# A change to a kernel

A Trainium2 kernel in raw Bass. Each change is traced through the code before it is run; then its result is given, and at the end why.

## The inputs

The reference program's inputs, by name, type and shape:

~~~text
r_dense_x: float32 [1024, 13]
r_discrete_x: int32 [1024, 26]
L0_rec_lin_emb: float32 [26, 100000, 1]
L0_rec_emb_W: float32 [26, 100000, 16]
L0_rec_dense_W: float32 [13, 1]
L0_rec_dense_b: float32 [1]
L0_rec_W1: float32 [429, 1024]
L0_rec_b1: float32 [1024]
L0_rec_bn1_g: float32 [1024]
L0_rec_bn1_b: float32 [1024]
L0_rec_W2: float32 [1024, 512]
L0_rec_b2: float32 [512]
L0_rec_bn2_g: float32 [512]
L0_rec_bn2_b: float32 [512]
L0_rec_W3: float32 [512, 256]
L0_rec_b3: float32 [256]
L0_rec_bn3_g: float32 [256]
L0_rec_bn3_b: float32 [256]
L0_rec_Wout: float32 [256, 1]
L0_rec_bout: float32 [1]
L0_rec_dense_proj: float32 [13, 16]
L0_rec_cin_W0: float32 [128, 39, 39]
L0_rec_cin_W1: float32 [128, 128, 39]
L0_rec_cin_W2: float32 [128, 128, 39]
L0_rec_cin_out_W: float32 [384, 1]
L0_rec_cin_out_b: float32 [1]
~~~

## The kernel

This version passes the check below.

~~~python
import concourse.bass as bass
from concourse import mybir
from contextlib import ExitStack
import math
P = 128
B = 1024
NS = 26
ND = 13
N = NS + ND
D = 16
V = 100000
F = 128
NT = B // P
NPAIR = NT // 2
DG = 4
NG = D // DG
CW = DG * P
NCH = 2 * NG
ROT = 21
RPT = 3
KT = ROT // RPT
KR = RPT * N
KQ = 2 * N
SLOT = N + 1
XR = 2 * SLOT + 1
EW = SLOT * D
DIN = NS * D + ND
H1, H2, H3 = 1024, 512, 256
K0, K1, K2, K3 = 4, H1 // P, H2 // P, H3 // P
KLAST = DIN - (K0 - 1) * P
PW = 2 * P
ROWS = [K1, K1, K1, K2, K2, K2, K3, K3, K3, K3]
AT = [sum(ROWS[:i]) for i in range(len(ROWS) + 1)]
NPRM = AT[-1]
WO = AT[9]
RSQ = 1.0 / math.sqrt(1.0 + 1e-5)
RING = 8
NW = 96
PLAN = {(c, 2): ("xt", c + 2) for c in range(NCH)} | {(c, 5): ("x3", c + 2) for c in range(NCH)}
PLAN |= {(c, 3): ("dn", (c + 2) // NG) for c in (NG - 2, 2 * NG - 2)}
PLAN |= {(3, 0): ("out", 1, 0), (3, 3): ("out", 1, 1), (3, 4): ("out", 1, 2), (3, 6): ("out", 1, 3),
         (4, 0): ("out", 1, 4), (4, 3): ("out", 1, 5), (4, 4): ("out", 1, 6), (4, 6): ("out", 1, 7),
         (5, 6): ("out", 2, 0), (6, 0): ("out", 2, 1), (6, 4): ("out", 2, 2), (6, 6): ("out", 2, 3),
         (7, 4): ("out", 3, 0), (7, 6): ("out", 3, 1)}
SPLITS = {(4, 2): (1, 0, K1 // 2), (5, 1): (1, K1 // 2, K1 // 2), (7, 1): (2, 0, K2)}
SW = N + ROT - 2
TB = 11
SELW = (KT + 1) * KR
def build(nc, dense_x, discrete_x, lin_emb, emb_W, dense_W, dense_b, W1, b1, g1, be1, W2, b2, g2, be2,
          W3, b3, g3, be3, Wout, bout, dense_proj, cin_W0, cin_W1, cin_W2, cin_out_W, cin_out_b,
          consts, out):
    fp32 = mybir.dt.float32
    fr = mybir.dt.float32r
    i32 = mybir.dt.int32
    ALU = mybir.AluOpType
    ACT = mybir.ActivationFunctionType
    AX = mybir.AxisListType
    emb_rows = emb_W.rearrange("f v d -> (f v) d")
    lin_rows = lin_emb.rearrange("f v d -> (f v) d")
    with ExitStack() as ctx:
        def sb(name, shape, dt=fp32):
            return ctx.enter_context(nc.sbuf_tensor(name, shape, dt))
        def pb(name, shape, dt=fp32):
            return ctx.enter_context(nc.psum_tensor(name, shape, dt))
        def sem(name):
            return ctx.enter_context(nc.semaphore(name))
        ident = sb("ident", [P, P])
        identr = sb("identr", [P, P], fr)
        sel = sb("sel", [XR, KT + 1, KR], fr)
        ones = sb("ones", [P, 1])
        cinw = sb("cinw", [P, 3])
        prm = sb("prm", [P, NPRM])
        scale = sb("scale", [P, K1 + K2 + K3])
        shift = sb("shift", [P, K1 + K2 + K3])
        scalars = sb("scalars", [P, 3])
        bias = sb("bias", [P, 1])
        proj = sb("proj", [P, ND, D])
        dW = sb("dW", [P, ND])
        Vx = sb("Vx", [P, NW])
        AH = sb("AH", [KR, KT, P], fr)
        AL = sb("AL", [KR, KT, P], fr)
        BH = sb("BH", [KR, KT, P], fr)
        BL = sb("BL", [KR, KT, P], fr)
        W1H = sb("W1H", [P, K0, H1], fr)
        W2H = sb("W2H", [P, K1, H2], fr)
        W3H = sb("W3H", [P, K2, H3], fr)
        with ExitStack() as early:
            d1raw, d2raw, d3raw = [early.enter_context(nc.sbuf_tensor(name, shape, fp32)) for name, shape in (
                ("d1raw", [P, K0, H1]), ("d2raw", [P, K1, H2]), ("d3raw", [P, K2, H3]))]
        W1L = sb("W1L", [P, K0, H1], fr)
        W2L = sb("W2L", [P, K1, H2], fr)
        W3L = sb("W3L", [P, K2, H3], fr)
        A0H = sb("A0H", [P, K0, PW], fr)
        A0L = sb("A0L", [P, K0, PW], fr)
        idx = sb("idx", [P, NT, NS], i32)
        idx_emb = sb("idx_emb", [P, 2, NS], i32)
        idx_lin = sb("idx_lin", [P, 2, NS], i32)
        dns = sb("dns", [P, NT, ND])
        L = sb("L", [P, 2, NS])
        lin = sb("lin", [P, NPAIR, 2, NS])
        dlin = sb("dlin", [P, NT, ND])
        E = [sb(f"E{p}", [P, EW]) for p in range(2)]
        EE = [sb(f"EE{p}", [P, D, XR], fr) for p in range(2)]
        XT = [sb(f"XT{p}", [XR, CW], fr) for p in range(2)]
        X3 = [sb(f"X3{p}", [KR, CW]) for p in range(2)]
        Q = [sb(f"Q{s}", [KR, CW]) for s in range(4)]
        A0 = sb("A0", [P, K0, P])
        lsum = sb("lsum", [P, NT])
        dsum = sb("dsum", [P, NT])
        base = sb("base", [P, NT])
        res = sb("res", [P, NT])
        with ExitStack() as early:
            def eb(name, shape, dt=fp32):
                return early.enter_context(nc.sbuf_tensor(name, shape, dt))
            cst = eb("cst", [XR, SELW])
            prm_rows = eb("prm_rows", [NPRM, P])
            byrow = eb("byrow", [P, N * (SW + 1)])
            bycol = eb("bycol", [P, N * (SW + 1)])
            rotw = eb("rotw", [P, ROT, N])
            w0raw = eb("w0raw", [P, N * N])
            w2col = eb("w2col", [P, NW])
        QH = [sb(f"QH{s}", [KR, CW], fr) for s in range(RING)]
        QL = [sb(f"QL{s}", [KR, CW], fr) for s in range(RING)]
        with ExitStack() as early:
            raw = eb("raw", [P, 2 * F * N])
        w2raw, w1raw = raw[:, 0:F * N], raw[:, F * N:2 * F * N]
        x1 = sb("x1", [P, CW])
        A1 = sb("A1", [P, K1, PW])
        A1H = sb("A1H", [P, K1, PW], fr)
        A1L = sb("A1L", [P, K1, PW], fr)
        A2, A2H, A2L = A1[:, 0:K2, :], A1H[:, 0:K2, :], A1L[:, 0:K2, :]
        A3 = sb("A3", [P, K3, NPAIR, PW])
        red = sb("red", [P, NT, P])
        redc = sb("redc", [P, P])
        psS = [pb(f"psS{s}", [P, 512]) for s in range(2)]
        psR = [pb(f"psR{s}", [P, 512]) for s in range(2)]
        psA = [pb(f"psA{s}", [P, 512]) for s in range(2)]
        psB = [pb(f"psB{s}", [P, 512]) for s in range(2)]
        idx_in = sem("idx_in")
        w2_in = sem("w2_in")
        w1_in = sem("w1_in")
        w0_in = sem("w0_in")
        cinw_in = sem("cinw_in")
        prm_in = sem("prm_in")
        id_in = sem("id_in")
        cst_in = sem("cst_in")
        small_in = sem("small_in")
        d1_in = sem("d1_in")
        d2_in = sem("d2_in")
        d3_in = sem("d3_in")
        emb_in = [sem(f"emb_in{p}") for p in range(2)]
        lin_in = sem("lin_in")
        out_st = sem("out_st")
        pool_step = sem("pool_step")
        pool_go = sem("pool_go")
        lin_done = sem("lin_done")
        ones_set = sem("ones_set")
        prm_ps = sem("prm_ps")
        prm_sb = sem("prm_sb")
        aff = sem("aff")
        aff_done = sem("aff_done")
        w2_col = sem("w2_col")
        v_ps = sem("v_ps")
        v_sb = sem("v_sb")
        t_ps = sem("t_ps")
        sq_done = sem("sq_done")
        rotw_done = sem("rotw_done")
        rt_ps = sem("rt_ps")
        rt_hi = sem("rt_hi")
        rt_lo = sem("rt_lo")
        sel_done = sem("sel_done")
        wh_done = sem("wh_done")
        wl_done = sem("wl_done")
        prod_done = sem("prod_done")
        hi_done = sem("hi_done")
        lo_done = sem("lo_done")
        st_full = sem("st_full")
        st_free = sem("st_free")
        rot_full = sem("rot_full")
        mul_done = sem("mul_done")
        qh_done = sem("qh_done")
        ql_done = sem("ql_done")
        acc_done = sem("acc_done")
        x1_done = sem("x1_done")
        xy_done = sem("xy_done")
        red_done = sem("red_done")
        tot_done = sem("tot_done")
        in_h = sem("in_h")
        in_l = sem("in_l")
        act_h = sem("act_h")
        act_l = sem("act_l")
        fin_ps = sem("fin_ps")
        fin_sb = sem("fin_sb")
        block = ctx.enter_context(nc.Block())
        jobs = [("xt", 0), ("dn", 0), ("x3", 0), ("xt", 1), ("x3", 1)]
        before = len(jobs)
        jobs += [PLAN[c, k] for c in range(NCH) for k in range(KT) if (c, k) in PLAN]
        job = {name: n for n, name in enumerate(jobs)}
        STP = len(jobs) - before
        last_jobs = [x for x in jobs if x[0] == "out" or x[1] < (NCH if x[0] != "dn" else 2)]
        last_job = {name: n for n, name in enumerate(last_jobs)}
        assert STP % 2 == 0
        assert all(job[kind, n + m] - STP <= job[kind, n]
                   for kind, n, m in (("xt", 0, NCH), ("xt", 1, NCH), ("x3", 0, NCH), ("x3", 1, NCH), ("dn", 0, 2)))
        def number(i, name):
            return (last_job if isinstance(i, int) and i == NPAIR - 1 else job)[name]
        def emptied(i, *name):
            return STP * i + number(i, name) + 1
        @block.sync
        def _(sp):
            sp.dma_start(idx[:, :, :], discrete_x.rearrange("(p t) f -> p t f", t=NT)).then_inc(idx_in, 16)
            sp.dma_start(w2raw, cin_W2.rearrange("g f m -> g (f m)")).then_inc(w2_in, 16)
            sp.dma_start(w0raw[:, :], cin_W0.rearrange("f m n -> f (m n)")).then_inc(w0_in, 16)
            sp.dma_start(ident[:, :], consts[:, SELW:SELW + P]).then_inc(id_in, 16)
            sp.dma_start(w1raw, cin_W1.rearrange("f c n -> f (c n)")).then_inc(w1_in, 16)
            sp.dma_start(cst[:, :], consts[0:XR, 0:SELW]).then_inc(cst_in, 16)
            sp.dma_start(dns[:, :, :], dense_x.rearrange("(p t) f -> p t f", t=NT)).then_inc(small_in, 16)
            sp.dma_start(proj[:, :, :].rearrange("p j d -> p (j d)"),
                         dense_proj.rearrange("j d -> (j d)").partition_broadcast(P)).then_inc(small_in, 16)
            sp.dma_start(d1raw[:, 0:K0 - 1, :],
                         W1[0:(K0 - 1) * P, :].rearrange("(k p) n -> p k n", p=P)).then_inc(d1_in, 16)
            sp.dma_start(d1raw[0:KLAST, K0 - 1, :], W1[(K0 - 1) * P:DIN, :]).then_inc(d1_in, 16)
            sp.dma_start(d2raw[:, :, :], W2.rearrange("(k p) n -> p k n", p=P)).then_inc(d2_in, 16)
            sp.dma_start(d3raw[:, :, :], W3.rearrange("(k p) n -> p k n", p=P)).then_inc(d3_in, 16)
            sp.dma_start(dW[:, :], dense_W.rearrange("j o -> (j o)").partition_broadcast(P)).then_inc(small_in, 16)
            for j, src in enumerate((dense_b, bout, cin_out_b)):
                sp.dma_start(scalars[:, j:j + 1], src.partition_broadcast(P)).then_inc(small_in, 16)
            sp.wait_ge(fin_sb, 1)
            sp.dma_start(out.rearrange("(p t) o -> p (t o)", t=NT), res[:, :]).then_inc(out_st, 16)
            sp.wait_ge(out_st, 16)
        @block.gpsimd
        def _(pool):
            def gather(dst, idx_col, rows, f, done):
                pool.indirect_dma_start(dst, None, rows, bass.IndirectOffsetOnAxis(ap=idx_col, axis=0),
                                        element_offset=f * V * rows.shape[1]).then_inc(done, 16)
            def gather_lin(dst):
                for p in range(2):
                    for f in range(NS):
                        gather(dst[:, p, f:f + 1], idx_lin[:, p, f:f + 1], lin_rows, f, lin_in)
            def gather_emb_next(i, copied):
                for p in range(2):
                    pool.wait_ge(emb_in[p], 16 * NS * i + 16 * NS)
                nc.gpsimd.tensor_copy(idx_emb[:, :, :], idx[:, bass.ds(2 * i + 2, 2), :]).then_inc(pool_step, 1)
                pool.wait_ge(pool_step, copied)
                for p in range(2):
                    pool.wait_ge(lo_done, 2 * i + p + 1)
                    pool.wait_ge(st_free, emptied(i, "dn", p))
                    pool.sem_inc(pool_go, 1)
                    for f in range(NS):
                        gather(E[p][:, f * D:(f + 1) * D], idx_emb[:, p, f:f + 1], emb_rows, f, emb_in[p])
            pool.wait_ge(idx_in, 16)
            nc.gpsimd.tensor_copy(idx_emb[:, :, :], idx[:, 0:2, :]).then_inc(pool_step, 1)
            nc.gpsimd.tensor_copy(idx_lin[:, :, :], idx[:, 0:2, :]).then_inc(pool_step, 1)
            pool.wait_ge(pool_step, 2)
            for p in range(2):
                for f in range(NS):
                    gather(E[p][:, f * D:(f + 1) * D], idx_emb[:, p, f:f + 1], emb_rows, f, emb_in[p])
            sub = nc.gpsimd.tensor_tensor
            pool.wait_ge(wh_done, 1)
            sub(W1L[:, 0:K0 - 1, :], d1raw[:, 0:K0 - 1, :], W1H[:, 0:K0 - 1, :].bitcast(fp32),
                ALU.subtract)
            sub(W1L[0:KLAST, K0 - 1, :], d1raw[0:KLAST, K0 - 1, :],
                W1H[0:KLAST, K0 - 1, :].bitcast(fp32), ALU.subtract).then_inc(wl_done, 1)
            pool.wait_ge(wh_done, 2)
            sub(W2L[:, :, :], d2raw[:, :, :], W2H[:, :, :].bitcast(fp32), ALU.subtract).then_inc(wl_done, 1)
            pool.wait_ge(wh_done, 3)
            sub(W3L[:, :, :], d3raw[:, :, :], W3H[:, :, :].bitcast(fp32), ALU.subtract).then_inc(wl_done, 1)
            gather_emb_next(0, 3)
            gather_lin(L)
            with pool.Fori(1, NPAIR - 1) as i:
                gather_emb_next(i, 3 * i + 1)
                pool.wait_ge(lin_in, 2 * 16 * NS * i)
                nc.gpsimd.tensor_copy(lin[:, bass.ds(i - 1, 1), :, :].rearrange("p a t f -> p (a t) f"),
                                      L[:, :, :]).then_inc(pool_step, 1)
                nc.gpsimd.tensor_copy(idx_lin[:, :, :], idx[:, bass.ds(2 * i, 2), :]).then_inc(pool_step, 1)
                pool.wait_ge(pool_step, 3 * i + 3)
                pool.sem_inc(pool_go, 1)
                gather_lin(L)
            pool.wait_ge(lin_in, 2 * 16 * NS * (NPAIR - 1))
            nc.gpsimd.tensor_copy(lin[:, NPAIR - 2, :, :], L[:, :, :]).then_inc(lin_done, 1)
            nc.gpsimd.tensor_copy(idx_lin[:, :, :], idx[:, 2 * NPAIR - 2:2 * NPAIR, :]).then_inc(pool_step, 1)
            pool.wait_ge(pool_step, 3 * (NPAIR - 1) + 1)
            gather_lin(lin[:, NPAIR - 1, :, :])
        def rt_bank(r):
            which, k = divmod(r, KT)
            ring = ([psR[0], psR[1], psS[0]], [psA[0], psB[0], psA[1], psB[1]])[which]
            return ring[k % len(ring)], r - len(ring) if k >= len(ring) else None
        @block.tensor
        def _(pe):
            mm = nc.tensor.matmul
            def rotations(which):
                pe.wait_ge(rotw_done, which + 1)
                for k in range(KT):
                    r = which * KT + k
                    bank, before = rt_bank(r)
                    if before is not None:
                        pe.wait_ge(rt_lo, before + 1)
                    nc.tensor.transpose(bank[0:KR, 0:P],
                                        rotw[:, RPT * k:RPT * k + RPT, :].rearrange("c r i -> c (r i)"),
                                        ident[:, :]).then_inc(rt_ps, 1)
            pe.wait_ge(w2_col, 1)
            pe.wait_ge(w2_in, 16)
            w2v = w2raw.rearrange("g (f m) -> g m f", m=N)
            for m in range(N):
                last = mm(psS[1][:, m:m + NW], w2v[:, m, :], w2col[:, :], start=True, stop=True)
            last.then_inc(v_ps, 1)
            pe.wait_ge(id_in, 16)
            rotations(0)
            pe.wait_ge(v_sb, 1)
            pe.wait_ge(w1_in, 16)
            w1v = w1raw.rearrange("f (c n) -> f n c", n=N)
            tb = [psA[0], psB[0], psA[1], psB[1]]
            for n in range(N):
                j = n % TB * SLOT
                last = mm(tb[n // TB][:, j:j + NW], w1v[:, n, :], Vx[:, :], start=True, stop=True)
                if (n + 1) % TB == 0 or n + 1 == N:
                    last.then_inc(t_ps, 1)
            pe.wait_ge(prm_in, 16 * len(ROWS))
            pe.wait_ge(rt_lo, KT)
            nc.tensor.transpose(psS[0][:, 0:NPRM], prm_rows[:, :], ident[0:NPRM, 0:NPRM]).then_inc(prm_ps, 1)
            def stage_bank(i, *name):
                n = number(i, name)
                if n >= 2:
                    pe.wait_ge(st_free, STP * i + n - 1)
                return psS[n % 2]
            def x_transpose(i, c):
                p, g = c // NG % 2, c % NG
                if g == 0:
                    pe.wait_ge(lo_done, 2 * i + c // NG + 1)
                ps = stage_bank(i, "xt", c)
                for d in range(DG):
                    last = mm(ps[0:XR, d * P:(d + 1) * P], EE[p][:, g * DG + d, :], identr[:, :],
                              start=True, stop=True)
                last.then_inc(st_full, 1)
            def dnn_transpose(i, t):
                ps = stage_bank(i, "dn", t)
                for k in range(K0):
                    last = nc.tensor.transpose(ps[:, k * P:(k + 1) * P], E[t % 2][:, k * P:(k + 1) * P], ident[:, :])
                last.then_inc(st_full, 1)
            def x_copies(i, c):
                pe.wait_ge(st_free, emptied(i, "xt", c))
                ps = stage_bank(i, "x3", c)
                mm(ps[0:KR, :], sel[:, KT, :], XT[c % 2][:, :], start=True, stop=True).then_inc(st_full, 1)
            def rotate(i, c, k):
                r = KT * c + k
                if k == 0:
                    pe.wait_ge(st_free, emptied(i, "xt", c))
                if r >= 2:
                    pe.wait_ge(mul_done, KT * NCH * i + r - 1)
                mm(psR[r % 2][0:KR, :], sel[:, k, :], XT[c % 2][:, :], start=True, stop=True).then_inc(rot_full, 1)
            def products(i, c, k):
                pe.wait_ge(ql_done, KT * (NCH * i + c) + k + 1)
                ka = KQ if k == KT - 1 else KR
                q = (KT * c + k) % RING
                h, l = QH[q][:, :], QL[q][:, :]
                first, lastk = k == 0, k == KT - 1
                mm(psA[c % 2][:, :], AH[0:ka, k, :], h[0:ka, :], start=first, stop=False)
                mm(psA[c % 2][:, :], AH[0:ka, k, :], l[0:ka, :], start=False, stop=False)
                mm(psA[c % 2][:, :], AL[0:ka, k, :], h[0:ka, :], start=False, stop=lastk)
                mm(psB[c % 2][:, :], BH[:, k, :], h, start=first, stop=False)
                mm(psB[c % 2][:, :], BH[:, k, :], l, start=False, stop=False)
                last = mm(psB[c % 2][:, :], BL[:, k, :], h, start=False, stop=lastk)
                if lastk:
                    last.then_inc(acc_done, 1)
            def outputs(i, n, m):
                kk = (K0, K1, K2)[n - 1]
                wh, wl, xh, xl = {1: (W1H, W1L, A0H, A0L), 2: (W2H, W2L, A1H, A1L), 3: (W3H, W3L, A2H, A2L)}[n]
                if m == 0:
                    pe.wait_ge(wl_done, n)
                    if n == 1:
                        pe.wait_ge(in_l, 2 * i + 2)
                    else:
                        pe.wait_ge(act_l, 3 * i + n)
                ps = stage_bank(i, "out", n, m)
                for k in range(kk):
                    rows = KLAST if n == 1 and k == K0 - 1 else P
                    w, v = wh[0:rows, k, m * P:(m + 1) * P], wl[0:rows, k, m * P:(m + 1) * P]
                    mm(ps[:, 0:PW], w, xh[0:rows, k, :], start=k == 0, stop=False)
                    mm(ps[:, 0:PW], w, xl[0:rows, k, :], start=False, stop=False)
                    last = mm(ps[:, 0:PW], v, xh[0:rows, k, :], start=False, stop=k == kk - 1)
                last.then_inc(st_full, 1)
            pe.wait_ge(sel_done, 2)
            pe.wait_ge(prm_sb, 1)
            x_transpose(0, 0)
            dnn_transpose(0, 0)
            x_copies(0, 0)
            x_transpose(0, 1)
            x_copies(0, 1)
            rotate(0, 0, 0)
            rotate(0, 0, 1)
            rotations(1)
            for k in range(2, KT):
                rotate(0, 0, k)
            pe.wait_ge(rt_lo, 2 * KT)
            run = {"xt": x_transpose, "dn": dnn_transpose, "x3": x_copies, "out": outputs}
            def pair(i, final):
                for c in range(NCH):
                    for k in range(KT):
                        if not (final and c + 1 == NCH):
                            rotate(i, c + 1, k)
                        products(i, c, k)
                        what, *which = PLAN.get((c, k), (None,))
                        if what == "out" or what and not (final and c + 2 >= NCH):
                            run[what](i, *which)
                        if final and c + 1 == NCH and k < NT - 2:
                            if k == 0:
                                pe.wait_ge(mul_done, KT * NT * NG)
                            logits(psR[0], k).then_inc(fin_ps, 1)
            def logits(bank, t):
                for k in range(K3):
                    mm(bank[:, t:t + 1], A3[:, k, t // 2, t % 2 * P:(t % 2 + 1) * P],
                       prm[:, WO + k:WO + k + 1], start=k == 0, stop=False)
                pe.wait_ge(tot_done, (t + 1) * (NG - 1))
                return mm(bank[:, t:t + 1], red[:, t, :], ones[:, :], start=False, stop=True)
            with pe.Fori(0, NPAIR - 1) as i:
                pair(i, False)
            pair(NPAIR - 1, True)
            pe.wait_ge(st_free, emptied(NPAIR - 1, "out", 3, K3 - 1))
            for t in (NT - 2, NT - 1):
                logits(psR[1], t).then_inc(fin_ps, 1)
        @block.scalar
        def _(act):
            for m in (2, 1, 0):
                act.dma_start(cinw[:, m:m + 1], cin_out_W[m * P:(m + 1) * P, :]).then_inc(cinw_in, 16)
            rows = [b1, g1, be1, b2, g2, be2, b3, g3, be3]
            for j, src in enumerate(rows):
                act.dma_start(prm_rows[AT[j]:AT[j + 1], :], src.rearrange("(m p) -> m p", p=P)).then_inc(prm_in, 16)
            act.dma_start(prm_rows[WO:WO + K3, :], Wout.rearrange("(m p) o -> m (p o)", p=P)).then_inc(prm_in, 16)
            copy = nc.scalar.copy
            act.wait_ge(ones_set, 1)
            act.wait_ge(cinw_in, 48)
            copy(w2col[:, 0:1], cinw[:, 2:3]).then_inc(w2_col, 1)
            copy(Vx[:, N:SLOT], cinw[:, 1:2])
            rows_of = byrow[:, 0:N * SW].rearrange("c (m n) -> c m n", n=SW)
            cols_of = bycol[:, 0:N * SW].rearrange("c (m n) -> c m n", n=SW)
            def square(src, n0):
                n = src.shape[1]
                turned = src.rearrange("c n m -> c m n")
                copy(rows_of[:, n0:n0 + n, 0:N], src)
                copy(rows_of[:, n0:n0 + n, N:SW], src[:, :, 0:SW - N])
                last = copy(cols_of[:, :, n0:n0 + n], turned)
                w = min(n, SW - N - n0)
                if w > 0:
                    last = copy(cols_of[:, :, N + n0:N + n0 + w], turned[:, :, 0:w])
                return last
            def high_rotations(which):
                for r in range(which * KT, (which + 1) * KT):
                    act.wait_ge(rt_ps, r + 1)
                    copy((AH, BH)[which][:, r % KT, :], rt_bank(r)[0][0:KR, 0:P]).then_inc(rt_hi, 1)
            act.wait_ge(w0_in, 16)
            square(w0raw[:, :].rearrange("c (n m) -> c n m", m=N), 0).then_inc(sq_done, 1)
            act.wait_ge(id_in, 16)
            copy(identr[:, :], ident[:, :]).then_inc(sel_done, 1)
            act.wait_ge(v_ps, 1)
            copy(Vx[:, 0:N], psS[1][:, 0:N]).then_inc(v_sb, 1)
            high_rotations(0)
            act.wait_ge(cst_in, 16)
            copy(sel[:, :, :].rearrange("r k m -> r (k m)"), cst[:, :]).then_inc(sel_done, 1)
            act.wait_ge(rotw_done, 1)
            for j, ps in enumerate([psA[0], psB[0], psA[1], psB[1]]):
                n = min(TB, N - j * TB)
                act.wait_ge(t_ps, j + 1)
                bank = ps[:, 0:n * SLOT].rearrange("c (n m) -> c n m", m=SLOT)
                copy(rotw[:, ROT - 1, j * TB:j * TB + n], bank[:, :, N])
                last = square(bank[:, :, 0:N], j * TB)
            last.then_inc(sq_done, 1)
            act.wait_ge(prm_ps, 1)
            copy(prm[:, :], psS[0][:, 0:NPRM]).then_inc(prm_sb, 1)
            def high_weights(layer):
                if layer == 1:
                    act.wait_ge(d1_in, 32)
                    copy(W1H[:, 0:K0 - 1, :], d1raw[:, 0:K0 - 1, :])
                    copy(W1H[0:KLAST, K0 - 1, :], d1raw[0:KLAST, K0 - 1, :]).then_inc(wh_done, 1)
                elif layer == 2:
                    act.wait_ge(d2_in, 16)
                    copy(W2H[:, :, :], d2raw[:, :, :]).then_inc(wh_done, 1)
                else:
                    act.wait_ge(d3_in, 16)
                    copy(W3H[:, :, :], d3raw[:, :, :]).then_inc(wh_done, 1)
            def full(i, *name):
                n = number(i, name)
                act.wait_ge(st_full, STP * i + n + 1)
                return psS[n % 2]
            def split_high(i, t):
                p = t % 2
                act.wait_ge(emb_in[p], 16 * NS * (i + t // 2 + 1))
                act.wait_ge(prod_done, 2 * i + t + 1)
                nc.scalar.copy(EE[p][:, :, 0:SLOT],
                               E[p][:, :].rearrange("b (n d) -> b d n", d=D)).then_inc(hi_done, 1)
            def round_high(i, c, k):
                r = KT * c + k
                act.wait_ge(mul_done, KT * NCH * i + r + 1)
                copy(QH[r % RING][:, :], Q[r % 4][:, :]).then_inc(qh_done, 1)
            def empty_xt(i, c):
                copy(XT[c % 2][:, :], full(i, "xt", c)[0:XR, :]).then_inc(st_free, 1)
            def empty_x3(i, c):
                copy(X3[c % 2][:, :], full(i, "x3", c)[0:KR, :]).then_inc(st_free, 1)
            def empty_dnn(i, t):
                ps = full(i, "dn", t)
                if t:
                    act.wait_ge(in_l, 2 * i + t)
                copy(A0[:, :, :].rearrange("a k b -> a (k b)"), ps[:, :]).then_inc(st_free, 1)
            def high_dnn_input(i, t):
                p = t % 2
                act.wait_ge(st_free, emptied(i, "dn", t))
                copy(A0H[:, :, p * P:(p + 1) * P], A0[:, :, :]).then_inc(in_h, 1)
            def relu(i, n, m):
                o = (0, K1, K1 + K2)[n - 1] + m
                if n == 3:
                    dst = A3[:, m, bass.ds(i, 1), :].rearrange("c a b -> c (a b)")
                else:
                    dst = (A1, A2)[n - 1][:, m, :]
                nc.scalar.activation(dst, full(i, "out", n, m)[:, 0:PW], ACT.Relu, bias=shift[:, o:o + 1],
                                     scale=scale[:, o:o + 1]).then_inc(st_free, 1)
            def high_activations(i, n, m0, mt):
                act.wait_ge(st_free, emptied(i, "out", n, m0 + mt - 1))
                src, dst = ((A1, A1H), (A2, A2H))[n - 1]
                copy(dst[:, m0:m0 + mt, :], src[:, m0:m0 + mt, :]).then_inc(act_h, 1)
            run = {"xt": empty_xt, "dn": empty_dnn, "x3": empty_x3, "out": relu}
            act.wait_ge(ones_set, 2)
            split_high(0, 0)
            empty_xt(0, 0)
            empty_dnn(0, 0)
            empty_x3(0, 0)
            empty_xt(0, 1)
            empty_x3(0, 1)
            round_high(0, 0, 0)
            round_high(0, 0, 1)
            high_rotations(1)
            for k in range(2, KT):
                round_high(0, 0, k)
                if k == 2:
                    high_dnn_input(0, 0)
            for layer in (1, 2, 3):
                high_weights(layer)
            act.wait_ge(aff_done, 1)
            def pair(i, final):
                def empty(c, k):
                    what, *which = PLAN.get((c, k), (None,))
                    if what == "out" or what and not (final and c + 2 >= NCH):
                        run[what](i, *which)
                for c in range(NCH):
                    for k in range(KT):
                        if not (final and c + 1 == NCH):
                            round_high(i, c + 1, k)
                        if k == 1 and c + 3 in (NG, 2 * NG) and not (final and c + 3 == 2 * NG):
                            split_high(i, (c + 3) // NG)
                        if k:
                            empty(c, k - 1)
                        if (c, k) in SPLITS:
                            high_activations(i, *SPLITS[c, k])
                        if k == 5 and PLAN.get((c, 3), ("",))[0] == "dn" and not (final and c + 2 >= NCH):
                            high_dnn_input(i, (c + 2) // NG)
                    act.wait_ge(acc_done, NCH * i + c + 1)
                    if final and c + 1 == NCH:
                        act.wait_ge(red_done, NCH * i + c)
                    copy(x1[:, :], psA[c % 2][:, :]).then_inc(x1_done, 1)
                    empty(c, KT - 1)
            with act.Fori(0, NPAIR - 1) as i:
                pair(i, False)
            pair(NPAIR - 1, True)
        @block.vector
        def _(dve):
            tt = nc.vector.tensor_tensor
            nc.vector.memset(w2col[:, :], 0.0)
            nc.vector.memset(Vx[:, :], 0.0)
            nc.vector.memset(ones[:, :], 1.0).then_inc(ones_set, 1)
            dve.wait_ge(ones_set, 1)
            for p in range(2):
                nc.vector.memset(E[p][:, DIN:SLOT * D - ND * D], 0.0)
                last = nc.vector.tensor_copy(EE[p][:, :, XR - 1:XR], ones[:, :].rearrange("p (a b) -> p a b", a=1).broadcast_to([P, D, 1]))
            last.then_inc(ones_set, 1)
            rows_of = byrow[:, :].rearrange("c (i j) -> c j i", i=N)
            cols_of = bycol[:, :].rearrange("c (i j) -> c j i", i=N)
            def rotations(which):
                dve.wait_ge(sq_done, which + 1)
                nc.vector.tensor_copy(rotw[:, 0, :], rows_of[:, 0, :])
                tt(rotw[:, 1:ROT - 1, :], rows_of[:, 1:ROT - 1, :], cols_of[:, 1:ROT - 1, :],
                   ALU.add).then_inc(rotw_done, 1)
            def low_rotations(which):
                lo, hi = ((AL, AH), (BL, BH))[which]
                for r in range(which * KT, (which + 1) * KT):
                    dve.wait_ge(rt_hi, r + 1)
                    tt(lo[:, r % KT, :], rt_bank(r)[0][0:KR, 0:P], hi[:, r % KT, :].bitcast(fp32),
                       ALU.subtract).then_inc(rt_lo, 1)
            nc.vector.memset(rotw[:, ROT - 1, :], 0.0)
            rotations(0)
            low_rotations(0)
            def dense_parts(i, t):
                p = t % 2
                x = dns[:, bass.ds(2 * i + t, 1), :].rearrange("b a j -> b (a j)")
                nc.vector.tensor_copy(E[p][:, NS * D:DIN], x)
                tt(E[p][:, (NS + 1) * D:].rearrange("b (j d) -> b j d", d=D),
                   dns[:, bass.ds(2 * i + t, 1), :].rearrange("b a j -> b j a").broadcast_to([P, ND, D]),
                   proj[:, :, :], ALU.mult).then_inc(prod_done, 1)
            def split_low(i, t):
                p = t % 2
                dve.wait_ge(hi_done, 2 * i + t + 1)
                tt(EE[p][:, :, SLOT:2 * SLOT], E[p][:, :].rearrange("b (n d) -> b d n", d=D),
                   EE[p][:, :, 0:SLOT].bitcast(fp32), ALU.subtract).then_inc(lo_done, 1)
            def multiply(i, c, k):
                r = KT * c + k
                if k == 0:
                    dve.wait_ge(st_free, emptied(i, "x3", c))
                if r >= 4:
                    dve.wait_ge(ql_done, KT * NCH * i + r - 3)
                dve.wait_ge(rot_full, KT * NCH * i + r + 1)
                tt(Q[r % 4][:, :], psR[r % 2][0:KR, :], X3[c % 2][:, :], ALU.mult).then_inc(mul_done, 1)
            def subtract(i, c, k):
                r = KT * c + k
                dve.wait_ge(qh_done, KT * NCH * i + r + 1)
                tt(QL[r % RING][:, :], Q[r % 4][:, :], QH[r % RING][:, :].bitcast(fp32),
                   ALU.subtract).then_inc(ql_done, 1)
            def chunk_products(i, c, between):
                for k in range(KT):
                    if k:
                        multiply(i, c, k)
                    if k:
                        subtract(i, c, k - 1)
                    between(k)
                subtract(i, c, KT - 1)
            def chunk_sum(i, c):
                dve.wait_ge(x1_done, NCH * i + c + 1)
                nc.vector.scalar_tensor_tensor(x1[:, :], psB[c % 2][:, :], cinw[:, 0:1], x1[:, :],
                                               ALU.add, ALU.mult).then_inc(xy_done, 1)
                dve.wait_ge(xy_done, NCH * i + c + 1)
                total = red[:, bass.ds(2 * i + c // NG, 1), :].rearrange("c a b -> c (a b)")
                part = total if c % NG == 0 else redc[:, :]
                nc.vector.tensor_reduce(part, x1[:, :].rearrange("c (d b) -> c b d", d=DG), AX.X,
                                        ALU.add).then_inc(red_done, 1)
                if c % NG:
                    dve.wait_ge(red_done, NCH * i + c + 1)
                    tt(total, total, redc[:, :], ALU.add).then_inc(tot_done, 1)
            def low_dnn_input(i, t):
                dve.wait_ge(in_h, 2 * i + t + 1)
                s = slice(t % 2 * P, (t % 2 + 1) * P)
                tt(A0L[:, :, s], A0[:, :, :], A0H[:, :, s].bitcast(fp32), ALU.subtract).then_inc(in_l, 1)
            def low_activations(i, piece, n, m0, mt):
                dve.wait_ge(act_h, 3 * i + piece + 1)
                x, h, l = ((A1, A1H, A1L), (A2, A2H, A2L))[n - 1]
                tt(l[:, m0:m0 + mt, :], x[:, m0:m0 + mt, :], h[:, m0:m0 + mt, :].bitcast(fp32),
                   ALU.subtract).then_inc(act_l, 1)
            dve.wait_ge(small_in, 6 * 16)
            dense_parts(0, 0)
            split_low(0, 0)
            rotations(1)
            multiply(0, 0, 0)
            multiply(0, 0, 1)
            subtract(0, 0, 0)
            low_rotations(1)
            for k in range(2, KT):
                multiply(0, 0, k)
                subtract(0, 0, k - 1)
                if k == 3:
                    low_dnn_input(0, 0)
            subtract(0, 0, KT - 1)
            dve.wait_ge(prm_sb, 1)
            o = 0
            steps = 0
            for l, m in enumerate((K1, K2, K3)):
                nc.vector.tensor_scalar(scale[:, o:o + m], prm[:, AT[3 * l + 1]:AT[3 * l + 2]], RSQ, None,
                                        ALU.mult).then_inc(aff, 1)
                dve.wait_ge(aff, steps + 1)
                tt(shift[:, o:o + m], prm[:, AT[3 * l]:AT[3 * l + 1]], scale[:, o:o + m], ALU.mult).then_inc(aff, 1)
                dve.wait_ge(aff, steps + 2)
                last = tt(shift[:, o:o + m], shift[:, o:o + m], prm[:, AT[3 * l + 2]:AT[3 * l + 3]], ALU.add)
                last.then_inc(aff_done if l == 2 else aff, 1)
                steps += 3 if l < 2 else 2
                o += m
            def pair(i, final):
                for c in range(NCH):
                    t = (c + 3) // NG
                    def between(k):
                        if c + 3 in (NG, 2 * NG) and not (final and t == 2):
                            if k == 0:
                                dense_parts(i, t)
                            if k == 2:
                                split_low(i, t)
                        if (c, k) in SPLITS:
                            low_activations(i, list(SPLITS).index((c, k)), *SPLITS[c, k])
                        if k == 6 and PLAN.get((c, 3), ("",))[0] == "dn" and not (final and c + 2 >= NCH):
                            low_dnn_input(i, (c + 2) // NG)
                    if final and c + 1 == NCH:
                        for k in range(KT):
                            between(k)
                    else:
                        chunk_products(i, c + 1, between)
                    if not (final and c + 2 >= NCH):
                        multiply(i, c + 2, 0)
                    chunk_sum(i, c)
            multiply(0, 1, 0)
            with dve.Fori(0, NPAIR - 1) as i:
                pair(i, False)
            pair(NPAIR - 1, True)
            dve.wait_ge(lin_done, 1)
            dve.wait_ge(lin_in, 2 * 16 * NS * NPAIR)
            nc.vector.tensor_reduce(lsum[:, :], lin[:, :, :, :].rearrange("b q t f -> b (q t) f"), AX.X,
                                    ALU.add).then_inc(aff, 1)
            tt(dlin[:, :, :], dns[:, :, :], dW[:, :].rearrange("b (a j) -> b a j", a=1).broadcast_to([P, NT, ND]),
               ALU.mult).then_inc(aff, 1)
            nc.vector.tensor_reduce(bias[:, :], scalars[:, :], AX.X, ALU.add).then_inc(aff, 1)
            dve.wait_ge(aff, steps + 3)
            nc.vector.tensor_reduce(dsum[:, :], dlin[:, :, :], AX.X, ALU.add).then_inc(aff, 1)
            dve.wait_ge(aff, steps + 4)
            nc.vector.scalar_tensor_tensor(base[:, :], lsum[:, :], bias[:, 0:1], dsum[:, :], ALU.add,
                                           ALU.add).then_inc(aff, 1)
            dve.wait_ge(aff, steps + 5)
            dve.wait_ge(fin_ps, NT - 2)
            tt(res[:, 0:NT - 2], psR[0][:, 0:NT - 2], base[:, 0:NT - 2], ALU.add)
            dve.wait_ge(fin_ps, NT)
            tt(res[:, NT - 2:NT], psR[1][:, NT - 2:NT], base[:, NT - 2:NT], ALU.add).then_inc(fin_sb, 1)
def _consts():
    import numpy as np
    c = np.zeros((P, SELW + P), np.float32)
    slot = [f if f < NS else f + 1 for f in range(N)]
    for k in range(KT + 1):
        for j in range(RPT):
            for i in range(N):
                col = k * KR + j * N + i
                rot = RPT * k + j
                if k < KT and rot == ROT - 1:
                    c[XR - 1, col] = 1.0
                    continue
                f = slot[(i + rot) % N] if k < KT else slot[i]
                c[f, col] = c[SLOT + f, col] = 1.0
    c[:, SELW:] = np.eye(P, dtype=np.float32)
    return c
_INS = ["r_dense_x", "r_discrete_x"] + ["L0_rec_" + n for n in (
    "lin_emb", "emb_W", "dense_W", "dense_b", "W1", "b1", "bn1_g", "bn1_b", "W2", "b2", "bn2_g", "bn2_b",
    "W3", "b3", "bn3_g", "bn3_b", "Wout", "bout", "dense_proj", "cin_W0", "cin_W1", "cin_W2",
    "cin_out_W", "cin_out_b")]
def kernel(**inputs):
    import numpy as _np
    import concourse.bacc as _bacc
    from concourse import mybir as _mybir
    from concourse.bass_utils import run_bass_kernel_spmd as _run
    nc = _bacc.Bacc("TRN2", target_bir_lowering=False, num_devices=1)
    arrays, args = {}, []
    for name in _INS + ["consts"]:
        a = _consts() if name == "consts" else _np.ascontiguousarray(inputs[name])
        arrays[f"in_{name}"] = a
        args.append(nc.dram_tensor(f"in_{name}", a.shape, _mybir.dt.from_np(a.dtype), kind="ExternalInput").ap())
    args.append(nc.dram_tensor("out_0", (B, 1), _mybir.dt.float32, kind="ExternalOutput").ap())
    build(nc, *args)
    r = _run(nc, [arrays], core_ids=[0])
    return r.results[0]["out_0"]
~~~

## The check

Each version is built for the chip and then run in the instruction-level simulator with its race detector on. The run must end, and the outputs must be finite and agree with the reference within bounds. A version can fail by a data race, a semaphore race, a deadlock, NaN or inf, wrong values, a read of memory that it has not written, or a refusal by the build. The simulator fills memory that was never written with NaN and refuses most reads of bytes that still belong to an earlier tile. The race detector takes semaphore waits and drains, with what follows from them, as order. Queue order serves between TensorE's matmuls and transposes, except in the row-tile case below; on another engine it does not order a compute instruction's write after an earlier compute instruction's read, whatever the distance. It also counts as data races, when nothing orders them, two engines on one PSUM bank and 32-partition quadrant, reads included; two matmuls from different row tiles of one tiling mode into one bank and quadrant; and two Pool instructions in which different Q7 cores both read or both write the same 16 partitions, the cores being counted from each operand's start partition. A wait on an engine's compute instruction covers its earlier compute instructions. Most reads of SBUF or PSUM bytes last written under another tensor's name are refused, padding included.

## Change 1, to the kernel above

~~~diff
--- before.py
+++ after.py
@@ -34,7 +34,9 @@
 NPRM = AT[-1]
 WO = AT[9]
 RSQ = 1.0 / math.sqrt(1.0 + 1e-5)
-RING = 8
+LA = 4
+RING = 7
+assert RING > LA and (NCH * KT) % RING == 0
 NW = 96
 PLAN = {(c, 2): ("xt", c + 2) for c in range(NCH)} | {(c, 5): ("x3", c + 2) for c in range(NCH)}
 PLAN |= {(c, 3): ("dn", (c + 2) // NG) for c in (NG - 2, 2 * NG - 2)}
@@ -66,6 +68,7 @@
             return ctx.enter_context(nc.semaphore(name))
         ident = sb("ident", [P, P])
         identr = sb("identr", [P, P], fr)
+        cst = sb("cst", [XR, SELW])
         sel = sb("sel", [XR, KT + 1, KR], fr)
         ones = sb("ones", [P, 1])
         cinw = sb("cinw", [P, 3])
@@ -76,6 +79,7 @@
         bias = sb("bias", [P, 1])
         proj = sb("proj", [P, ND, D])
         dW = sb("dW", [P, ND])
+        w2col = sb("w2col", [P, NW])
         Vx = sb("Vx", [P, NW])
         AH = sb("AH", [KR, KT, P], fr)
         AL = sb("AL", [KR, KT, P], fr)
@@ -112,13 +116,11 @@
         with ExitStack() as early:
             def eb(name, shape, dt=fp32):
                 return early.enter_context(nc.sbuf_tensor(name, shape, dt))
-            cst = eb("cst", [XR, SELW])
             prm_rows = eb("prm_rows", [NPRM, P])
             byrow = eb("byrow", [P, N * (SW + 1)])
             bycol = eb("bycol", [P, N * (SW + 1)])
             rotw = eb("rotw", [P, ROT, N])
             w0raw = eb("w0raw", [P, N * N])
-            w2col = eb("w2col", [P, NW])
         QH = [sb(f"QH{s}", [KR, CW], fr) for s in range(RING)]
         QL = [sb(f"QL{s}", [KR, CW], fr) for s in range(RING)]
         with ExitStack() as early:
@@ -288,9 +290,9 @@
         @block.tensor
         def _(pe):
             mm = nc.tensor.matmul
-            def rotations(which):
+            def rotations(which, tiles):
                 pe.wait_ge(rotw_done, which + 1)
-                for k in range(KT):
+                for k in tiles:
                     r = which * KT + k
                     bank, before = rt_bank(r)
                     if before is not None:
@@ -305,7 +307,7 @@
                 last = mm(psS[1][:, m:m + NW], w2v[:, m, :], w2col[:, :], start=True, stop=True)
             last.then_inc(v_ps, 1)
             pe.wait_ge(id_in, 16)
-            rotations(0)
+            rotations(0, range(KT))
             pe.wait_ge(v_sb, 1)
             pe.wait_ge(w1_in, 16)
             w1v = w1raw.rearrange("f (c n) -> f n c", n=N)
@@ -383,29 +385,33 @@
             pe.wait_ge(prm_sb, 1)
             x_transpose(0, 0)
             dnn_transpose(0, 0)
+            rotations(1, range(4))
             x_copies(0, 0)
-            x_transpose(0, 1)
-            x_copies(0, 1)
             rotate(0, 0, 0)
             rotate(0, 0, 1)
-            rotations(1)
-            for k in range(2, KT):
+            rotations(1, range(4, KT))
+            x_transpose(0, 1)
+            rotate(0, 0, 2)
+            x_copies(0, 1)
+            for k in range(3, LA):
                 rotate(0, 0, k)
             pe.wait_ge(rt_lo, 2 * KT)
             run = {"xt": x_transpose, "dn": dnn_transpose, "x3": x_copies, "out": outputs}
             def pair(i, final):
                 for c in range(NCH):
                     for k in range(KT):
-                        if not (final and c + 1 == NCH):
-                            rotate(i, c + 1, k)
+                        ahead = KT * c + k + LA
+                        if not (final and ahead >= KT * NCH):
+                            rotate(i, *divmod(ahead, KT))
                         products(i, c, k)
                         what, *which = PLAN.get((c, k), (None,))
                         if what == "out" or what and not (final and c + 2 >= NCH):
                             run[what](i, *which)
-                        if final and c + 1 == NCH and k < NT - 2:
-                            if k == 0:
+                        if final and c + 1 == NCH and KT - LA <= k < KT - 1:
+                            if k == KT - LA:
                                 pe.wait_ge(mul_done, KT * NT * NG)
-                            logits(psR[0], k).then_inc(fin_ps, 1)
+                            for t in (2 * (k - KT + LA), 2 * (k - KT + LA) + 1):
+                                logits(psR[0], t).then_inc(fin_ps, 1)
             def logits(bank, t):
                 for k in range(K3):
                     mm(bank[:, t:t + 1], A3[:, k, t // 2, t % 2 * P:(t % 2 + 1) * P],
@@ -443,19 +449,34 @@
                 if w > 0:
                     last = copy(cols_of[:, :, N + n0:N + n0 + w], turned[:, :, 0:w])
                 return last
-            def high_rotations(which):
-                for r in range(which * KT, (which + 1) * KT):
+            def high_rotations(which, tiles):
+                for r in (which * KT + k for k in tiles):
                     act.wait_ge(rt_ps, r + 1)
                     copy((AH, BH)[which][:, r % KT, :], rt_bank(r)[0][0:KR, 0:P]).then_inc(rt_hi, 1)
+            def high_weights(layer, k, m):
+                raw, high, tiles, loaded, by = {1: (d1raw, W1H, K0, d1_in, 32), 2: (d2raw, W2H, K1, d2_in, 16),
+                                                3: (d3raw, W3H, K2, d3_in, 16)}[layer]
+                rows = KLAST if layer == 1 and k == K0 - 1 else P
+                act.wait_ge(loaded, by)
+                last = copy(high[0:rows, k:k + m, :], raw[0:rows, k:k + m, :])
+                if k + m == tiles:
+                    last.then_inc(wh_done, 1)
+            def split_high(i, t):
+                p = t % 2
+                act.wait_ge(emb_in[p], 16 * NS * (i + t // 2 + 1))
+                act.wait_ge(prod_done, 2 * i + t + 1)
+                nc.scalar.copy(EE[p][:, :, 0:SLOT],
+                               E[p][:, :].rearrange("b (n d) -> b d n", d=D)).then_inc(hi_done, 1)
             act.wait_ge(w0_in, 16)
             square(w0raw[:, :].rearrange("c (n m) -> c n m", m=N), 0).then_inc(sq_done, 1)
             act.wait_ge(id_in, 16)
             copy(identr[:, :], ident[:, :]).then_inc(sel_done, 1)
             act.wait_ge(v_ps, 1)
             copy(Vx[:, 0:N], psS[1][:, 0:N]).then_inc(v_sb, 1)
-            high_rotations(0)
+            high_rotations(0, range(KT))
             act.wait_ge(cst_in, 16)
             copy(sel[:, :, :].rearrange("r k m -> r (k m)"), cst[:, :]).then_inc(sel_done, 1)
+            high_weights(1, 0, 1)
             act.wait_ge(rotw_done, 1)
             for j, ps in enumerate([psA[0], psB[0], psA[1], psB[1]]):
                 n = min(TB, N - j * TB)
@@ -463,30 +484,18 @@
                 bank = ps[:, 0:n * SLOT].rearrange("c (n m) -> c n m", m=SLOT)
                 copy(rotw[:, ROT - 1, j * TB:j * TB + n], bank[:, :, N])
                 last = square(bank[:, :, 0:N], j * TB)
+                if j == 0:
+                    high_weights(1, 1, 1)
+                elif j == 1:
+                    act.wait_ge(ones_set, 2)
+                    split_high(0, 0)
             last.then_inc(sq_done, 1)
             act.wait_ge(prm_ps, 1)
             copy(prm[:, :], psS[0][:, 0:NPRM]).then_inc(prm_sb, 1)
-            def high_weights(layer):
-                if layer == 1:
-                    act.wait_ge(d1_in, 32)
-                    copy(W1H[:, 0:K0 - 1, :], d1raw[:, 0:K0 - 1, :])
-                    copy(W1H[0:KLAST, K0 - 1, :], d1raw[0:KLAST, K0 - 1, :]).then_inc(wh_done, 1)
-                elif layer == 2:
-                    act.wait_ge(d2_in, 16)
-                    copy(W2H[:, :, :], d2raw[:, :, :]).then_inc(wh_done, 1)
-                else:
-                    act.wait_ge(d3_in, 16)
-                    copy(W3H[:, :, :], d3raw[:, :, :]).then_inc(wh_done, 1)
             def full(i, *name):
                 n = number(i, name)
                 act.wait_ge(st_full, STP * i + n + 1)
                 return psS[n % 2]
-            def split_high(i, t):
-                p = t % 2
-                act.wait_ge(emb_in[p], 16 * NS * (i + t // 2 + 1))
-                act.wait_ge(prod_done, 2 * i + t + 1)
-                nc.scalar.copy(EE[p][:, :, 0:SLOT],
-                               E[p][:, :].rearrange("b (n d) -> b d n", d=D)).then_inc(hi_done, 1)
             def round_high(i, c, k):
                 r = KT * c + k
                 act.wait_ge(mul_done, KT * NCH * i + r + 1)
@@ -517,22 +526,22 @@
                 src, dst = ((A1, A1H), (A2, A2H))[n - 1]
                 copy(dst[:, m0:m0 + mt, :], src[:, m0:m0 + mt, :]).then_inc(act_h, 1)
             run = {"xt": empty_xt, "dn": empty_dnn, "x3": empty_x3, "out": relu}
-            act.wait_ge(ones_set, 2)
-            split_high(0, 0)
             empty_xt(0, 0)
             empty_dnn(0, 0)
+            high_rotations(1, range(4))
             empty_x3(0, 0)
+            high_rotations(1, range(4, KT))
+            round_high(0, 0, 0)
             empty_xt(0, 1)
+            round_high(0, 0, 1)
             empty_x3(0, 1)
-            round_high(0, 0, 0)
-            round_high(0, 0, 1)
-            high_rotations(1)
-            for k in range(2, KT):
+            high_dnn_input(0, 0)
+            high_weights(1, 2, 1)
+            for k in range(2, LA):
                 round_high(0, 0, k)
-                if k == 2:
-                    high_dnn_input(0, 0)
-            for layer in (1, 2, 3):
-                high_weights(layer)
+                high_weights(1, 3, 1) if k == 2 else high_weights(2, 0, 4)
+            high_weights(2, 4, 4)
+            high_weights(3, 0, 4)
             act.wait_ge(aff_done, 1)
             def pair(i, final):
                 def empty(c, k):
@@ -541,8 +550,9 @@
                         run[what](i, *which)
                 for c in range(NCH):
                     for k in range(KT):
-                        if not (final and c + 1 == NCH):
-                            round_high(i, c + 1, k)
+                        ahead = KT * c + k + LA
+                        if not (final and ahead >= KT * NCH):
+                            round_high(i, *divmod(ahead, KT))
                         if k == 1 and c + 3 in (NG, 2 * NG) and not (final and c + 3 == 2 * NG):
                             split_high(i, (c + 3) // NG)
                         if k:
@@ -552,8 +562,6 @@
                         if k == 5 and PLAN.get((c, 3), ("",))[0] == "dn" and not (final and c + 2 >= NCH):
                             high_dnn_input(i, (c + 2) // NG)
                     act.wait_ge(acc_done, NCH * i + c + 1)
-                    if final and c + 1 == NCH:
-                        act.wait_ge(red_done, NCH * i + c)
                     copy(x1[:, :], psA[c % 2][:, :]).then_inc(x1_done, 1)
                     empty(c, KT - 1)
             with act.Fori(0, NPAIR - 1) as i:
@@ -577,15 +585,15 @@
                 nc.vector.tensor_copy(rotw[:, 0, :], rows_of[:, 0, :])
                 tt(rotw[:, 1:ROT - 1, :], rows_of[:, 1:ROT - 1, :], cols_of[:, 1:ROT - 1, :],
                    ALU.add).then_inc(rotw_done, 1)
-            def low_rotations(which):
+            def low_rotations(which, tiles):
                 lo, hi = ((AL, AH), (BL, BH))[which]
-                for r in range(which * KT, (which + 1) * KT):
+                for r in (which * KT + k for k in tiles):
                     dve.wait_ge(rt_hi, r + 1)
                     tt(lo[:, r % KT, :], rt_bank(r)[0][0:KR, 0:P], hi[:, r % KT, :].bitcast(fp32),
                        ALU.subtract).then_inc(rt_lo, 1)
             nc.vector.memset(rotw[:, ROT - 1, :], 0.0)
             rotations(0)
-            low_rotations(0)
+            low_rotations(0, range(KT))
             def dense_parts(i, t):
                 p = t % 2
                 x = dns[:, bass.ds(2 * i + t, 1), :].rearrange("b a j -> b (a j)")
@@ -611,14 +619,6 @@
                 dve.wait_ge(qh_done, KT * NCH * i + r + 1)
                 tt(QL[r % RING][:, :], Q[r % 4][:, :], QH[r % RING][:, :].bitcast(fp32),
                    ALU.subtract).then_inc(ql_done, 1)
-            def chunk_products(i, c, between):
-                for k in range(KT):
-                    if k:
-                        multiply(i, c, k)
-                    if k:
-                        subtract(i, c, k - 1)
-                    between(k)
-                subtract(i, c, KT - 1)
             def chunk_sum(i, c):
                 dve.wait_ge(x1_done, NCH * i + c + 1)
                 nc.vector.scalar_tensor_tensor(x1[:, :], psB[c % 2][:, :], cinw[:, 0:1], x1[:, :],
@@ -644,16 +644,13 @@
             dense_parts(0, 0)
             split_low(0, 0)
             rotations(1)
+            low_rotations(1, range(4))
             multiply(0, 0, 0)
-            multiply(0, 0, 1)
-            subtract(0, 0, 0)
-            low_rotations(1)
-            for k in range(2, KT):
+            low_rotations(1, range(4, KT))
+            for k in range(1, LA):
                 multiply(0, 0, k)
                 subtract(0, 0, k - 1)
-                if k == 3:
-                    low_dnn_input(0, 0)
-            subtract(0, 0, KT - 1)
+            low_dnn_input(0, 0)
             dve.wait_ge(prm_sb, 1)
             o = 0
             steps = 0
@@ -680,15 +677,14 @@
                             low_activations(i, list(SPLITS).index((c, k)), *SPLITS[c, k])
                         if k == 6 and PLAN.get((c, 3), ("",))[0] == "dn" and not (final and c + 2 >= NCH):
                             low_dnn_input(i, (c + 2) // NG)
-                    if final and c + 1 == NCH:
-                        for k in range(KT):
-                            between(k)
-                    else:
-                        chunk_products(i, c + 1, between)
-                    if not (final and c + 2 >= NCH):
-                        multiply(i, c + 2, 0)
+                    for k in range(KT):
+                        ahead = KT * c + k + LA
+                        if not (final and ahead >= KT * NCH):
+                            multiply(i, *divmod(ahead, KT))
+                        if not (final and ahead > KT * NCH):
+                            subtract(i, *divmod(ahead - 1, KT))
+                        between(k)
                     chunk_sum(i, c)
-            multiply(0, 1, 0)
             with dve.Fori(0, NPAIR - 1) as i:
                 pair(i, False)
             pair(NPAIR - 1, True)
~~~

### Trace

1. Hunks in order.
- `LA = 4`, `RING = 7`: slots of `QH`, `QL`.
- `cst`, `w2col`: permanent, no longer under `QH`/`QL`.
- PE `rotations(which, tiles)`, new prologue order: `rt_ps`, `rt_lo`, psA, psB, psR, psS.
- PE loop: rotate at `KT*c+k+LA`; logits at k = 3..5, two each, on psR[0].
- ACT: `high_rotations` by tiles, `high_weights` by tiles (`wh_done`), `split_high` moved into the j loop, prologue order, `round_high` four ahead, the `red_done` wait before the last `x1` copy removed.
- DVE: `low_rotations` by tiles, `chunk_products` removed, `multiply`/`subtract` four and three ahead, `multiply(0, 1, 0)` removed.

2. Space, in bytes per partition. N=39, KR=117, SELW=936. ident to `sel`: 512+512+3744+3744 = 8512. Small ones 320, then proj, dW, w2col, Vx 1652: 10484. AH..BL 14336: 24820. W1H..W3H 36864 and W1L..W3L 36864: 98548. A0H/A0L 8192: 106740. idx to dlin 3120: 109860. E 5120, EE 10368, XT 4096, X3 4096, Q 8192, A0 2048, four sums 128: 143908. QH+QL 14·2048 = 28672: 172580. Then `raw` needs 39936 (x1..redc need 39424): 212516, about 212704 with 32-byte padding. The Trainium skill gives about 208 KiB usable, 212992. The growth is 3744+384−4096 = 32 bytes. It fits narrowly.

3. Does the early group still fit under the smaller rings? prm_rows 512, byrow 9204, bycol 9204, rotw 3276, w0raw 6084 make 28280, about 28352 padded, against 28672. It does not reach into `raw`, which is live at the same time; moving `cst` and `w2col` out is what makes this so.

4. Who still reads those bytes when `QH` is first written? `round_high(0, 0, 0)` now follows `high_rotations(1, range(4, KT))`, which waits `rt_ps` up to 14, so PE has read all of `rotw`. PE had waited `rotw_done` 2, so byrow and bycol are read; `prm_ps` was waited by ACT. The first `QL` write follows `qh_done` 1, hence the same. Closed.

5. Prologue by hand. PE: xt0 (psS0), dn0 (psS1), rotation tiles r=7..10 into psA0, psB0, psA1, psB1, x3 0, rotate 0 and 1, tiles 11..13 (waiting `rt_lo` 8..10), xt1, rotate 2, x3 1, rotate 3. ACT: empty xt0, dn0 (`st_free` 2), tiles 7..10, empty x3 0 (3), tiles 11..13, round 0, empty xt1 (4), round 1, empty x3 1 (5). DVE: low tiles 7..10, multiply 0, low tiles 11..13, multiply 1, subtract 0, and so on. Tile 11 needs `rt_lo` 8, which needs `rt_hi` 8: both precede any wait on tile 11. `multiply(0,0,0)` needs `st_free` 3 and `rot_full` 1, both ahead. Rotate 2 needs `mul_done` 1, rotate 3 needs 2. Subtract 2 needs round 2, which needs `mul_done` 3. No cycle. The job order is still that of `jobs`.

6. Moved `split_high(0, 0)` in the j loop, j == 1: could it wait on something behind `sq_done` 2? It needs `prod_done` 1 from `dense_parts(0, 0)`, which stands before DVE's `rotations(1)`; that needs `low_rotations(0, ...)`, so `rt_hi` 7, issued by ACT already. `emb_in[0]` comes from Pool's first gathers. `ones_set` 2 covers the memset of `E` columns 429..431. Closed.

7. `high_weights` by tiles: `wh_done` rises at 3+1=4, 4+4=8, 0+4=4, in order 1, 2, 3. The prologue calls (1,0) (1,1) (1,2) (1,3) (2,0,4) (2,4,4) (3,0,4) cover all tiles; the last of layer 1 uses 45 rows. `d1_in` is waited to 32. Pool's in-place `sub` over `d1raw` comes after each `wh_done`, which covers ACT's earlier pieces. Closed.

8. Loop indices. Prologue handles r = 0..3; pair i handles r = 4..59, with c reaching 8 in non-final pairs, where `job` has ("xt", 8) and ("x3", 8). 56 is a multiple of 7, 4 and 2, so slots carry over pairs. Final: multiplies to 55; `ahead > KT * NCH` lets subtract 55 run at (7,3). Counts reach 224.

9. Is a 7-slot ring enough? `round_high` r waits multiply r, which waited rotate r. PE issues rotate r after `products` r−5, so readers of slot r−7 are past. DVE's subtract r−7 precedes multiply r. For `QL`, subtract r follows multiply r, the same cover. `Q[r % 4]` is held by `ql_done` r−3. Closed.

10. `XT[c % 2]`: `("xt", c + 2)` runs at (c,2). Rotate there is 7c+6 = (c,6), issued before the transpose, so `st_full` covers the last reader. It closes with nothing to spare. `X3[c % 2]` is refilled at ACT (c,6), after `round_high` 7c+10, whose `mul_done` covers multiply (c,6).

11. Removed `red_done` wait: may ACT overwrite `x1` while DVE reduces chunk c−1? The copy waits `acc_done` c, whose `products(c, 6)` waits `ql_done` for 7c+6. DVE does that subtract at (c,3), after `chunk_sum(c-1)`. For the last, subtract 55 at (7,3) follows chunk 6's sum. The cover now holds for every chunk. psA/psB reuse: `products(c+2, 0)` needs subtract 7c+14, at DVE (c+1,4), after `chunk_sum(c)`, which itself waited `x1_done`. Closed.

12. Steady-state cycles. At (c,k) PE rotate 7c+k+4 needs multiply 7c+k+2; products needs subtract 7c+k, done three trips before. `split_low` at k=2 needs ACT's split at k=1, after `dense_parts` at k=0. `low_activations` (5,1) and (7,1) need ACT pieces whose relus come from earlier PE steps; PE waits them at (5,6) and (7,4). `chunk_sum(c)` needs PE (c,6), whose rotate 7c+10 needs multiply 7c+8. No cycle.

13. Logits: at PE (7,3) `mul_done` 224 is waited; multiply 55 is at DVE (7,2) and its rotate at PE (7,2). t = 0..5 over k = 3..5 gives `fin_ps` 6. psR[0] has no further rotate, and t = 6, 7 use psR[1] while DVE reads psR[0]. `tot_done` 18 comes from pair 2, and `A3` of pairs 0..2 is covered by later `st_free` waits.

14. No fault remains. The riskiest new access is the last `x1` copy without `red_done`, closed by `pe.wait_ge(ql_done, KT * (NCH * i + c) + k + 1)`; the tightest margin is space. The forecast is a pass.

Verdict before the run: it passes the check (chance of passing: 90 in 100).

### Result

The version passed the check.

## Why change 1 passed

A near version failed with a data race:

~~~text
RaceCondition: Single-core race (core 0)
WRITE(raw) without proper synchronization with prior op WRITE(w2col) which is DVE instruction #1, but this WRITE is only synchronized with DVE instructions through #0. The current op is SDMA packets on HWDGE queue of SP (qSPDynamicHW) engines 0,1,2,3,4,5,6,7,8,9,10,11,12,13,14,15 (#1 on engine 0).
Prior Instruction I-3989 : DVE Memset out=[dt.float32@w2col_set:[[96, 128], [1, 96]]] mode=Const constant=0 
[cut]
~~~

From that version to this one:

~~~diff
--- before.py
+++ after.py
@@ -69,4 +69,5 @@
         ident = sb("ident", [P, P])
         identr = sb("identr", [P, P], fr)
+        cst = sb("cst", [XR, SELW])
         sel = sb("sel", [XR, KT + 1, KR], fr)
         ones = sb("ones", [P, 1])
@@ -79,4 +80,5 @@
         proj = sb("proj", [P, ND, D])
         dW = sb("dW", [P, ND])
+        w2col = sb("w2col", [P, NW])
         Vx = sb("Vx", [P, NW])
         AH = sb("AH", [KR, KT, P], fr)
@@ -115,5 +117,4 @@
             def eb(name, shape, dt=fp32):
                 return early.enter_context(nc.sbuf_tensor(name, shape, dt))
-            cst = eb("cst", [XR, SELW])
             prm_rows = eb("prm_rows", [NPRM, P])
             byrow = eb("byrow", [P, N * (SW + 1)])
@@ -121,5 +122,4 @@
             rotw = eb("rotw", [P, ROT, N])
             w0raw = eb("w0raw", [P, N * N])
-            w2col = eb("w2col", [P, NW])
         QH = [sb(f"QH{s}", [KR, CW], fr) for s in range(RING)]
         QL = [sb(f"QL{s}", [KR, CW], fr) for s in range(RING)]
~~~

The place most likely to break is the boundary between the early group and `raw`. Both are live at the start: SP fills `w2raw` by DMA after no wait, while DVE's `nc.vector.memset(w2col[:, :], 0.0)` runs.

With `RING = 7` the `QH` and `QL` slots cover 14 × 2048 = 28672 bytes per partition. `prm_rows`, `byrow`, `bycol`, `rotw` and `w0raw` need 28280, or 28352 if each is padded to 32. They end below `raw`.

The near version kept `cst` (3744) and `w2col` (384) in that group: 32408 bytes, 3736 past the slots. `w2col`, allocated last, then lay wholly inside `raw`. The message names exactly that pair: `WRITE(raw)` by SP's DMA against `WRITE(w2col)` by the DVE `Memset`. The lines `cst = sb("cst", [XR, SELW])` and `w2col = sb("w2col", [P, NW])` remove the overlap. By the same padded sum, moving only `cst` would leave 28736 bytes, still 64 over (not run).

In the kernel before the change `RING = 8` protected the group: 32768 bytes against 32408. The deciding rule, from the message, is that a DMA's write and an engine's write to shared bytes need proper synchronization; the sizes come from the code.

The removed `red_done` wait is replaced by `ql_done`, since subtract `7c+6` now follows `chunk_sum(c-1)`.

On a chip. No chip run of this version is shown, and a pass in the simulator leaves that open.

The trace in hindsight. The forecast was right. Step 3 decided it: it summed the early group to 28280 bytes against 28672 and tied the fit to moving `cst` and `w2col` out, which the near version had not done. Recounted with the same values: 212516 bytes in step 2, `st_free` 3 and `rt_lo` 8..10 in step 5, subtract 55 at (7,3) in step 8, and `fin_ps` 6 and `tot_done` 18 in step 13. The padding to 32 bytes is assumed and no printed line of the kernel shows it. The result settles the removed `red_done` wait for the simulator only.

To carry over. When a ring of buffers is shortened, add up every temporary allocated in the same bytes and compare the end with the next live tensor. A DMA that waits on nothing can already be writing there.
